# A change to a kernel

A Trainium2 kernel in raw Bass. Each change is traced through the code before it is run; then its result is given, and at the end why.

## The inputs

From the reference program:

~~~python
kernel_name = 'mk_decoder_postln_d1_seqx_r8_5c6ec9'
~~~

The reference program's inputs, by name, type and shape:

~~~text
x: float32 [16, 64, 256]
ctx_1024: float32 [16, 64, 128]
L0_attn_Wq: float32 [256, 256]
L0_attn_Wk: float32 [256, 256]
L0_attn_Wv: float32 [256, 256]
L0_attn_Wo: float32 [256, 256]
L0_attn_Wbeta: float32 [256, 16]
L0_attn_ln_w: float32 [16, 16]
L0_attn_ln_b: float32 [16, 16]
L0_attn_Wg1: float32 [256, 16]
L0_attn_Wg2: float32 [16, 256]
L0_attn_norm_w: float32 [256]
L0_xattn_Wq: float32 [256, 2048]
L0_xattn_Wk: float32 [128, 2048]
L0_xattn_Wv: float32 [128, 2048]
L0_xattn_Wo: float32 [2048, 256]
L0_xattn_gq: float32 [128]
L0_xattn_gk: float32 [128]
L0_ffn_w_gate_up: float32 [1408, 256]
L0_ffn_w_down: float32 [256, 704]
~~~

## The kernel

This version passes the check below. Parts that the changes do not touch are left out, as marked.

~~~python
from contextlib import ExitStack
import concourse.bass as bass
from concourse import mybir
F32 = mybir.dt.float32
BF16 = mybir.dt.bfloat16
ALU = mybir.AluOpType
ACT = mybir.ActivationFunctionType
AX = mybir.AxisListType
P = 128
B, T, D = 16, 64, 256
H, DH, C = 16, 16, 16
NCH = T // C
KT = D // P
XH, XD, CD = 16, 128, 128
FF = 704
NT = B * T // P
CW = KT * B * C
G = KT * B
# ... lines 19 to 21 left out
FP = FF // 2
ROUND = 12582912.0
TTT_EPS, RMS_EPS, LN_EPS, Q_EPS = 1e-6, 1e-5, 1e-5, 1e-8
BANK = 512
GW = 2 * C + 32
NKU = 2 * XH
LT = NT - 1
KEY_PLACES = [(1, 2), (2, 2, 1, 1, 2, 1), (2, 2, 1, 1, 2, 1), (2, 3, 4, 2)]
def decoder_block(nc, x, ctx_in, Wq, Wk, Wv, Wo, Wbeta, ln_w, ln_b, Wg1, Wg2, norm_w,
                  XWq, XWk, XWv, XWo, gq, gk, w1_in, w2_in, out):
    stack = ExitStack()
    with stack:
        slab_words = 53200
        stack.enter_context(nc.sbuf_tensor("slab", [P, slab_words], F32))
        base = nc.sbuf_base - slab_words * 4
        cursor = [0]
        at_of = {}
        def place(name, words, dtype=F32, parts=P, over=None):
            n = words if dtype == F32 else words * 2
            if over:
                at_of[name] = at_of[over]
                return nc.alloc_sbuf_tensor_at(name, [parts, n], dtype, offset=base + at_of[over] * 4)
            at_of[name] = cursor[0]
            t = nc.alloc_sbuf_tensor_at(name, [parts, n], dtype, offset=base + cursor[0] * 4)
            cursor[0] += (words + 7) // 8 * 8
            assert cursor[0] <= slab_words, (name, cursor[0])
            return t
        ident = place("ident", P)
        ident_b = place("ident_b", P // 2, BF16)
        ones = place("ones", P)
        mask_h = place("mask_h", 32)
        tri = place("tri", C)
        eps_t = place("eps_t", 8)
        mhalf = place("mhalf", 16)
        gqs = place("gqs", 8)
        gks = place("gks", 8)
        ctx2 = place("ctx2", B * CD)
        mvo = place("mvo", XH * D)
        w1t = place("w1t", KT * FF, BF16)
        w2t = place("w2t", NK2 * D // 2, BF16)
        s1 = place("s1", 2 * FF)
        s2 = place("s2", D)
        wo = place("wo", KT * D)
        ogt = place("ogt", KT * B * T)
# ... lines 66 to 71 stand in the diff
        w2n = place("w2n", KT * FF)
        xwv = place("xwv", XH * XD)
        xwo = place("xwo", XH * D)
        assert cursor[0] <= kt_at + 6 * XH * P
        cursor[0] = kt_at + 6 * XH * P
        xt = place("xt", KT * B * T)
        xwvt = place("xwvt", XH * CD)
        assert cursor[0] <= after_kt
        cursor[0] = at_of["ctx2"] + G * (C + 32)
        ksq3 = place("ksq3", BANK)
        assert cursor[0] <= at_of["mvo"]
        cursor[0] = after_kt
        ak = place("ak", G * (C + 32), over="ctx2")
        ttt_at = cursor[0]
        at_of["kq"] = cursor[0]
        cursor[0] += NCH * G * 2 * C
        xn = place("xn", NT * D, over="kq")
        xwk = place("xwk", XH * XD)
        ctxt = place("ctxt", B * T)
        krow = place("krow", BANK, over="ctxt")
        pR = place("pR", NCH * CW)
        onehot = place("onehot", 64)
        kinv = place("kinv", P)
        idt_at = at_of["kinv"] - at_of["kq"]
        kqi = place("kqi", 2 * idt_at, over="kq")
        kq, idt = kqi[:, 0:NCH * G * 2 * C], kqi[:, idt_at:idt_at + 32]
        qbR = place("qbR", NCH * CW)
        sgR = place("sgR", NCH * CW)
        negeta = place("negeta", NCH * G)
        wR, wb, w2R = (place(n, KT * 32) for n in ("wR", "wb", "w2R"))
        nwc = place("nwc", KT * 32)
        chain_at = cursor[0]
# ... lines 104 to 109 left out
        wg2 = place("wg2", D)
        bgt = place("bgt", B * T)
        ss = place("ss", NCH * G)
        sd = place("sd", NCH * G)
        diag = place("diag", NW1 * P)
        w2q = place("w2q", KT * FF // 2, BF16)
        prelim_end = cursor[0]
        cursor[0] = chain_at
        khR, sq, gwx, xh = (place(n, w) for n, w in (("khR", CW), ("sq", CW), ("gwx", 2 * CW), ("xh", CW)))
        gw, gx = gwx[:, 0:CW], gwx[:, CW:2 * CW]
        dd = place("dd", CW, over="khR")
        uR = place("uR", CW, over="sq")
        us_ = place("us_", CW, over="gwx")
        ub = place("ub", 2 * CW)
        st = place("st", 2 * CW)
        sup = place("sup", CW)
        m12 = place("m12", 2 * G)
        m1, m2 = m12[:, 0:G], m12[:, G:2 * G]
        vs, sdc, rs, rn = (place(n, G) for n in ("vs", "sdc", "rs", "rn"))
        qhR, osq, oR = (place(n, CW) for n in ("qhR", "osq", "oR"))
        ovs, osd, ors = (place(n, G) for n in ("ovs", "osd", "ors"))
        cursor[0] = max(cursor[0], prelim_end)
        cursor[0] += 80
        kb = place("kb", 2 * CW)
# ... lines 134 to 139 stand in the diff
        ksq = (ksq0, ksq1, ksq2, ksq3)
        cursor[0] = at_of["wR"]
        rr = place("rr", D)
        assert cursor[0] <= chain_at
        cursor[0] = chain_at
        qt = place("qt", XH * P)
        pr = place("pr", 2 * XH * T)
        assert cursor[0] <= at_of["sup"]
        late = {}
        for n, w in (("pt", XH * T), ("x2", 3 * D), ("st6", 8), ("mv", 8), ("rstd", 8), ("am", 8), ("inv", 8),
                     ("sx", 8 * 3), ("sh", 16), ("qf", D), ("yd", D), ("x3", 2 * D)):
            late[n] = place(n, w)
        xq = place("xq", D // 2, BF16)
        xqt = place("xqt", KT * P // 2, BF16)
        hqt = place("hqt", NK2 * P // 2, BF16)
        rkb = place("rkb", 2 * XH * T)
        assert at_of["rkb"] == at_of["kb"] and XH * T == 2 * CW
        pt, x2, st6, mv, rstd, am, inv, sx, sh, qf, yd, x3 = late.values()
        cursor[0] = at_of["kq"] + NT * D
        x1t = place("x1t", 2 * KT * P)
        qsq = place("qsq", 2 * BANK)
        qsum = place("qsum", 2 * P)
        rw = place("rw", D)
        assert cursor[0] <= at_of["xwk"]
        cxp = place("cxp", XH * P)
        gs = place("gs", FF)
        assert cursor[0] <= at_of["pR"]
        xwq = []
        for n, at in enumerate((at_of["pR"], at_of["qbR"], at_of["sgR"], at_of["pR"] + KT * BANK)):
            cursor[0] = at
            xwq.append(place("xwq%d" % n, KT * BANK))
        cursor[0] = at_of["qbR"] + KT * BANK
        us = place("us", FF)
        assert cursor[0] <= at_of["sgR"]
        cursor[0] = at_of["sgR"] + KT * BANK
        sg = place("sg", FF)
        hq = place("hq", FF // 2, BF16)
        qraw_ss, rq, mx, sm, rsm = (place(n, XH) for n in ("qss", "rq", "mx", "sm", "rsm"))
        assert cursor[0] <= at_of["wR"]
        ps = stack.enter_context(nc.psum_tensor("ps", [P, 8 * BANK], F32))
        def bank(n, w=BANK, at=0):
            return ps[:, n * BANK + at:n * BANK + at + w]
        kroot = nc.dram_tensor("kroot", [2, B // 2, XH, T], F32).ap()
        kscale = nc.dram_tensor("kscale", [B, XH * T], F32).ap()
        sems = {}
        def sem(name):
            if name not in sems:
                sems[name] = stack.enter_context(nc.semaphore(name))
            return sems[name]
        def groups(ap, w):
            return ap.rearrange("p (g w) -> p g w", w=w)
        def spread(ap, n, w):
            return ap.rearrange("p (g o) -> p g o", o=1).broadcast_to([P, n, w])
        def per_feature(ap):
            return ap.rearrange("p (a o w) -> p a o w", o=1, w=32).broadcast_to([P, KT, B // 2, 32])
        def chunk4(ap):
# ... lines 196 to 201 stand in the diff
        def kq_half(t, c, hh):
            return kq_g[:, t, (c * KT + hh) * B:(c * KT + hh + 1) * B]
        def chunk_half(t, c, hh):
            return groups(t[:, (c * KT + hh) * B * C:(c * KT + hh + 1) * B * C], C)
        def feature_half(t, hh):
            return t[:, :].rearrange("p (c a b s) -> p a c b s", c=NCH, a=KT, b=B)[:, hh]
        EARLY = (slice(0, 2), slice(2, NT))
        def of_tiles(t, w, part):
            n = CW // KT // NT // w
            return t[:, 0:KT * NT * n * w].rearrange("p (a g w) -> p a g w", a=KT, w=w)[:, :, part.start * n:part.stop * n]
        def sums_of(t, part):
            return t[:, 0:G].rearrange("p (a g) -> p a g", a=KT)[:, :, 2 * part.start:2 * part.stop]
        def unit_of(n):
            return divmod(n, XH)
        jobs = []
        def job(kind, *key, by):
            jobs.append((kind, key, by))
        for n in range(4):
            job("xt", n, by="act" if n % 2 == 0 else "dve")
        for half in range(2):
            for hh in range(KT):
                job("k", hh, half, by="dve")
        for kind, by in (("q", "act"), ("v", "act")):
# ... lines 225 to 253 left out
        def pipeline():
            for i in range(-2, LT):
                yield i, i >= 0, i >= 1, i >= 2, i >= 3, i >= -1, i + 2 < NT
# ... lines 257 to 296 left out
        def _(sp):
            def load(dst, src, name):
                sp.dma_start(dst, src).then_inc(sem("ld_" + name), 16)
# ... lines 300 to 310 left out
            for j in range(4):
                src = ln_w.rearrange("h e -> (h e)").rearrange("(o a j w) -> o j a w", o=1, j=4, w=32)[:, j]
                load(wR[32 * j:32 * j + 32, :].rearrange("p (a w) -> p a w", w=32), src.broadcast_to([32, KT, 32]), "vec")
# ... lines 314 to 347 left out
            def load_xwq(qn):
                load(xwq[qn][:, :].rearrange("p (k n) -> p k n", k=KT),
                     XWq[:, qn * BANK:(qn + 1) * BANK].rearrange("(k p) n -> p k n", p=P), "xwq%d" % qn)
# ... lines 351 to 368 left out
            for i in range(NT + 3):
                if i >= 3:
                    t = i - 3
                    sp.wait_ge(sem("x3_ready"), t + 1)
                    sp.dma_start(o[t * P:(t + 1) * P, :], x3[:, (t % 2) * D:(t % 2 + 1) * D]).then_inc(sem("stored%d" % (t % 2)), 16)
                if i + 2 < NT:
                    scale_rows(i + 2)
            sp.wait_ge(sem("stored0"), 16 * (NT // 2))
            sp.wait_ge(sem("stored1"), 16 * (NT // 2))
        @block.tensor
        def _(pe):
            mm = nc.tensor.matmul
            def wait(pair):
                pe.wait_ge(*pair)
            def open_job(kind, *key):
                n = index_of[(kind, key)]
                if n >= 8:
                    wait(emptied_by(bank_left(n)))
                return job_banks[n]
            def done(ins):
                ins.then_inc(sem("job_done"), 1)
            def tiles(h):
                for g in range(h * B, (h + 1) * B):
                    for j in range(4):
# ... lines 393 to 401 stand in the diff
                              kq[part, col:col + C], start=True, stop=True)
                last.then_inc(sem("a_done"), 1)
            def with_identity(part, col):
                gap = idt_at - col
# ... lines 406 to 412 stand in the diff
                    if c < NCH - 1:
                        out, moving = ps[part, g * GW:(g + 1) * GW], with_identity(part, col)
                    else:
                        out, moving = ps[part, g * GW:g * GW + 2 * C], kq[part, col:col + 2 * C]
                    last = mm(out, st[part, g * 32:(g + 1) * 32], moving, start=g % (BANK // GW) == 0, stop=False,
                              skip_group_check=True)
                last.then_inc(sem("kh_done"), 1)
            def own_terms(c, h):
                pe.wait_ge(sem("at_ready"), c + 1)
                pe.wait_ge(sem("kbr_ready"), c + 1)
                pe.wait_ge(sem("ub_ready"), 4 * (2 * c + h + 1))
                w = C + 32 if c < NCH - 1 else C
                for g, j, part in tiles(h):
                    last = mm(ps[part, g * GW + C:g * GW + C + w], ub[part, g * 32:(g + 1) * 32],
                              ak[part, g * (C + 32):g * (C + 32) + w],
                              start=c == 0 and g % (BANK // GW) == 0, stop=True, skip_group_check=True)
                last.then_inc(sem("mg_done"), 1)
            pe.wait_ge(sem("consts"), 2)
            for n in range(4):
                half, kt_ = n // 2, n % 2
                if kt_ == 0:
                    pe.wait_ge(sem("ld_x%d" % half), 64)
                bk = open_job("xt", n)
                for t in range(4):
# ... lines 437 to 439 left out
            def projected(kind, w, hh, half):
                bk = open_job(kind, hh, half)
                for k in range(KT):
                    last = mm(bank(bk), w[:, k * D + hh * P:k * D + (hh + 1) * P],
                              xt[:, k * B * T + half * BANK:k * B * T + (half + 1) * BANK], start=k == 0, stop=k == KT - 1)
# ... lines 445 to 457 left out
            for half in range(2):
                bk = open_job("beta", half)
                for k in range(KT):
                    last = mm(bank(bk), wbg[:, k * P:(k + 1) * P],
                              xt[:, k * B * T + half * BANK:k * B * T + (half + 1) * BANK], start=k == 0, stop=k == KT - 1)
# ... lines 463 to 472 left out
            for hh in range(KT):
                for half in range(2):
                    bk = open_job("gate", hh, half)
                    done(mm(bank(bk), wg2[:, hh * P:(hh + 1) * P], bgt[:, half * BANK:(half + 1) * BANK], start=True, stop=True))
# ... lines 477 to 486 left out
            for n in range(3):
                bk = open_job("s1", n)
                w = min(BANK, NW1 * P - n * BANK)
                last = mm(bank(bk, w), ones[:, :], diag[:, n * BANK:n * BANK + w], start=True, stop=True)
# ... lines 491 to 503 left out
            for n in range(8):
                bk = open_job("mvo", n)
                for t in range(2):
                    h = n * 2 + t
                    last = mm(bank(bk, D, t * D), xwvt[:, h * CD:(h + 1) * CD], xwo[:, h * D:(h + 1) * D], start=True, stop=True)
# ... lines 509 to 515 left out
            done(mm(bank(bk, D), ones[:, :], diag[:, 0:D], start=True, stop=True))
# ... lines 517 to 529 left out
            def warm(bk, n):
                for _ in range(n):
                    mm(bank(bk), ident_b[:, :], w1t[:, 0:BANK], start=True, stop=True)
            def key_sum(n):
                half, h = unit_of(n)
                rows = slice(32 * (h % 4), 32 * (h % 4) + 32)
# ... lines 536 to 539 left out
                mm(bank(5)[rows, :], onehot[:, at:at + 32], ksq[n % 4][:, :], start=n < 4, stop=n >= NKU - 4,
                   skip_group_check=True).then_inc(sem("k_summed"), 1)
            def key_unit(n):
                if n == 0:
                    pe.wait_ge(sem("ld_xwk"), 16)
                if n < NKU:
# ... lines 546 to 548 left out
                    mm(bank(6 + n % 2), xwk[:, h * XD:(h + 1) * XD], ctxt[:, half * BANK:(half + 1) * BANK], start=True, stop=True)\
# ... lines 550 to 579 left out
            def open_turn(kind, i, n=0):
# ... lines 581 to 585 left out
                elif bk < 2:
                    pe.wait_ge(sem("q_copied"), 4 * NT)
                    pe.wait_ge(sem("q_squared"), 4 * NT)
                elif bk < 6:
                    pe.wait_ge(sem("s_read"), NT)
# ... lines 591 to 593 left out
            def q_quarter(i, qn):
# ... lines 595 to 602 left out
                for t in range(4):
                    for k in range(KT):
                        last = mm(bank(n % 2, P, t * P), xwq[qn][:, k * BANK + t * P:k * BANK + (t + 1) * P],
# ... lines 606 to 612 left out
            def square_sums(i, half):
                bk = open_tp("qsum", i, half)
                for j in range(2):
                    n = 4 * i + 2 * half + j
                    pe.wait_ge(sem("q_squared"), n + 1)
                    for t in range(4):
                        last = mm(ps[32 * t:32 * t + 32, bk * BANK:bk * BANK + P], onehot[:, 31 - j:63 - j],
                                  qsq[:, j * BANK + t * P:j * BANK + (t + 1) * P], start=j == 0, stop=j == 1)
                last.then_inc(sem("tp_done"), 1)
            def sums_by_token(i):
# ... lines 623 to 625 left out
                for half in range(2):
                    last = mm(bank(bk, XH // 2, half * XH // 2), qsum[:, half * P:(half + 1) * P], pick, start=True, stop=True)
                last.then_inc(sem("tp_done"), 1)
            def p_transpose(i):
                pe.wait_ge(sem("p_ready"), i + 1)
                for n in range(2):
                    bk = open_tp("pt", i, n)
                    for t in range(4):
                        col = (i % 2) * XH * T + (n * 4 + t) * P
                        last = nc.tensor.transpose(bank(bk, P, t * P), pr[:, col:col + P], ident[:, :])
                    last.then_inc(sem("tp_done"), 1)
            def scores(i, heads):
# ... lines 638 to 640 left out
                for h in heads:
                    for b2 in range(2):
                        last = mm(ps[b2 * T:(b2 + 1) * T, 4 * BANK + h * T:4 * BANK + (h + 1) * T],
# ... lines 644 to 647 left out
            def context_sum(i, n):
# ... lines 649 to 654 left out
                rows = slice(odd * T, odd * T + T)
                b = 2 * i + b2
                turn_done(mm(bank(bk), ctx2[rows, b * CD:(b + 1) * CD],
                             pt[rows, :].rearrange("p (h q) -> p h q", q=P)[:, :, b2 * T:(b2 + 1) * T], start=True, stop=True))
            def attention_out(i, heads):
                for h in heads:
# ... lines 661 to 663 left out
                    last = mm(bank(turn_banks[turn_of[("y", i, 0)]], D), context_of(i)[:, h * P:(h + 1) * P],
# ... lines 665 to 674 left out
            def gate_up(i, pieces):
                pe.wait_ge(sem("tp_evac"), tp_of[("xqt", i, 0)] + 1)
                for n in pieces:
                    bk = open_turn("gu", i, n)
                    col = (n % 2) * FF + (n // 2) * FP
                    for k in range(KT):
                        last = mm(bank(bk, FP), xqt[:, k * P:(k + 1) * P], w1t[:, k * 2 * FF + col:k * 2 * FF + col + FP],
# ... lines 682 to 691 left out
            def ffn_down(i):
                pe.wait_ge(sem("tp_evac"), tp_of[("hqt", i, 0)] + 1)
                bk = open_turn("down", i)
                for k in range(NK2):
                    w = P if k < NK2 - 1 else FFL
                    last = mm(bank(bk, D), hqt[0:w, k * P:(k + 1) * P], w2t[0:w, k * D:(k + 1) * D], start=k == 0, stop=k == NK2 - 1)
                turn_done(last)
            def ttt_out(i):
# ... lines 700 to 703 left out
                for k in range(KT):
                    last = mm(bank(bk, D), ogt[:, k * B * T + i * P:k * B * T + (i + 1) * P], wo[:, k * D:(k + 1) * D],
# ... lines 706 to 817 left out
        def _(act):
# ... lines 819 to 834 left out
            for n in range(0, 4, 2):
                bk = job_at("xt", n)
                emptied(A(xt_view(n), bank(bk).rearrange("p (b c s) -> p b c s", b=B, c=2), ACT.Copy))
            for hh in range(KT):
                for half in range(2):
                    bk = job_at("q", hh, half)
                    o = kq[:, :].rearrange("p (c a b t s) -> p c a t b s", c=NCH, a=KT, b=B, t=2)
                    for c in range(2):
                        ins = A(o[:, half * 2 + c, hh, 1], bank(bk, CW // 2, c * (CW // 2)).rearrange("p (b s) -> p b s", s=C), ACT.Silu)
                    emptied(ins)
            act.wait_ge(sem("k_sumsq"), 1)
            act.wait_ge(sem("consts"), 2)
            A(sd[:, :], ss[:, :], ACT.Sqrt, bias=eps_t[:, 0:1], scale=1.0).then_inc(sem("k_root"), 1)
            def chunk_halves(t, hh, half):
                return t[:, half * 2 * CW:(half + 1) * 2 * CW].rearrange("p (c a w) -> p c a w", c=2, a=KT)[:, :, hh]
            act.wait_ge(sem("wb_ready"), 2)
            for hh in range(KT):
                for half in range(2):
                    bk = job_at("v", hh, half)
                    emptied(A(chunk_halves(qbR, hh, half), bank(bk).rearrange("p (c w) -> p c w", c=2), ACT.Identity,
                              bias=wb[:, 3 * KT + hh:3 * KT + hh + 1], scale=wb[:, 2 * KT + hh:2 * KT + hh + 1]))
            for half in range(2):
                bk = job_at("beta", half)
                A(bgt[:, half * BANK:(half + 1) * BANK], bank(bk), ACT.Copy).then_inc(sem("bg_copied"), 1)
            for half in range(2):
                bk = job_at("beta", half)
                emptied(A(tmp1[:, half * BANK:(half + 1) * BANK], bank(bk), ACT.Sigmoid))
# ... lines 862 to 870 stand in the diff
                      ACT.Copy, scale=mask_of(h)).then_inc(sem("kb_ready"), 1)
            act.wait_ge(sem("ld_gain"), 32)
            act.wait_ge(sem("ld_nw"), 16 * KT)
            act.wait_ge(sem("ld_wo"), 16)
            for k in range(KT):
                A(wo[:, k * D:(k + 1) * D], wo[:, k * D:(k + 1) * D], ACT.Copy, scale=nwc[:, k:k + 1]).then_inc(sem("wo_scaled"), 1)
# ... lines 877 to 883 stand in the diff
            for hh in range(KT):
                for half in range(2):
                    bk = job_at("gate", hh, half)
                    emptied(A(chunk_halves(tmp1, hh, half), bank(bk).rearrange("p (c w) -> p c w", c=2), ACT.Sigmoid))
            for n in range(4):
                bk = job_at("xwvt", n)
                emptied(A(xwvt[:, n * BANK:(n + 1) * BANK], bank(bk), ACT.Copy))
            for n in range(3):
                bk = job_at("s1", n)
                w = min(BANK, NW1 * P - n * BANK)
                emptied(A(s1[:, n * BANK:n * BANK + w], bank(bk, w), ACT.Copy))
            for n in range(4):
                bk = job_at("w1t", n)
                k, part = n // 2, n % 2
                lo, hi = (0, 6) if part == 0 else (6, NW1)
                emptied(A(w1t[:, (k * NW1 + lo) * P:(k * NW1 + hi) * P], bank(bk).bitcast(BF16)[:, 0:(hi - lo) * P], ACT.Copy))
            k_blocks(1)
            for n in range(8):
                bk = job_at("mvo", n)
                emptied(A(mvo[:, n * BANK:(n + 1) * BANK], bank(bk), ACT.Copy))
            bk = job_at("s2", 0)
            emptied(A(s2[:, :], bank(bk, D), ACT.Copy))
            bk = job_at("w2t", 0)
            emptied(A(w2t[:, 0:3 * D], bank(bk).bitcast(BF16)[:, 0:3 * D], ACT.Copy))
            bk = job_at("w2t", 1)
            A(w2t[:, 3 * D:5 * D], bank(bk).bitcast(BF16)[:, 0:2 * D], ACT.Copy)
            emptied(A(w2t[0:FFL, 5 * D:6 * D], bank(bk)[0:FFL, :].bitcast(BF16)[:, 2 * D:3 * D], ACT.Copy))
            act.wait_ge(sem("q_terms"), KT * NCH)
            for hh in range(KT):
                o = feature_half(tmp1, hh)
                A(o, o, ACT.Copy, scale=wb[:, hh:hh + 1]).then_inc(sem("g_scaled"), 1)
            def key_unit(n):
                if n < NKU:
# ... lines 917 to 922 left out
                    A(o, bank(6 + n % 2).rearrange("p (i t) -> p i t", t=P), ACT.Copy, scale=gks[:, 1:2]).then_inc(sem("key_emptied"), 1)
                if n in (XH + 1, NKU):
# ... lines 925 to 928 left out
                    A(krow[:, :], bank(5), ACT.Sqrt, bias=eps_t[:, 1:2], scale=1.0 / XD).then_inc(sem("k_rooted"), 1)
            def root_of(src, dst, ready, n, done):
                act.wait_ge(sem(ready), n)
                A(dst, src, ACT.Sqrt, bias=eps_t[:, 0:1], scale=1.0 / DH).then_inc(sem(done), 1)
            def state_root(c, h):
                own = slice(h * B, (h + 1) * B)
# ... lines 935 to 944 left out
                A(of_tiles((osq, st)[n], 32, part), of_tiles(oR, 32, part), ACT.Square).then_inc(sem("o_squared"), 1)
            def gated_part_root(n):
                part = EARLY[n]
                act.wait_ge(sem("ovs_ready"), 2 * NCH - 2 + n)
                A(sums_of(osd, part), sums_of(ovs, part), ACT.Sqrt, bias=eps_t[:, 0:1], scale=1.0 / DH).then_inc(sem("osd_ready"), 1)
            def output_root(n):
                root_of(ovs[:, :], osd[:, :], "ovs_ready", n, "osd_ready")
            def last_root(n):
                part = EARLY[n // 2]
                act.wait_ge(sem("last_sums"), n + 1)
                A(sums_of(sdc, part), sums_of(vs, part), ACT.Sqrt, bias=eps_t[:, 0:1], scale=1.0 / DH).then_inc(sem("last_sd"), 1)
            units = iter(range(NKU + 1))
            def keys(n):
                for _ in range(n):
                    key_unit(next(units))
            keys(KEY_PLACES[0][0])
            A(eps_t[:, 2:3], eps_t[:, 1:2], ACT.Sqrt)
            keys(KEY_PLACES[0][1])
            for c in range(1, NCH):
                places = KEY_PLACES[c]
                state_root(c, 0)
                if c >= 2:
                    output_root(2 * c - 2)
# ... lines 968 to 977 stand in the diff
                if c < NCH - 1:
                    gated_square(c - 1)
                    keys(places[-1])
            gated_part_square(0)
            last_root(0)
            gated_part_root(0)
            keys(1)
            last_root(1)
            keys(places[-1] - 1)
            last_root(2)
            gated_part_square(1)
            def turn(kind, i, n=0):
                at = turn_of[(kind, i, n)]
                act.wait_ge(sem("turn_done"), at + 1)
                return turn_banks[at]
            def freed(ins):
                ins.then_inc(sem("turn_act"), 1)
            def q_copy(i, qn):
                n = 4 * i + qn
                act.wait_ge(sem("q_done"), n + 1)
                if qn == 0 and i >= 1:
                    act.wait_ge(sem("sc_done"), i)
                A(qt[:, qn * BANK:(qn + 1) * BANK], bank(n % 2), ACT.Copy).then_inc(sem("q_copied"), 1)
            def q_square(i, qn):
# ... lines 1002 to 1005 left out
                A(qsq[:, (n % 2) * BANK:(n % 2 + 1) * BANK], bank(n % 2), ACT.Square).then_inc(sem("q_squared"), 1)
# ... lines 1007 to 1009 left out
            def tp_out(kind, i, n=0):
                at = tp_of[(kind, i, n)]
                src = bank(2 + at % 2)
                act.wait_ge(sem("tp_done"), at + 1)
                if kind == "qsum":
                    ins = A(qsum[:, n * P:(n + 1) * P], src[:, 0:P], ACT.Copy)
                elif kind == "qss":
                    if i >= 1:
                        act.wait_ge(sem("rq_ready"), i)
                    if 1 <= i < LT:
                        ins = A(qraw_ss[:, :], src[:, 0:XH], ACT.Copy)
                    else:
                        ins = A(qraw_ss[:, :], src[:, 0:XH], ACT.Sqrt, bias=eps_t[:, 1:2], scale=1.0 / XD)
                elif kind == "pt":
                    ins = A(pt[:, n * BANK:(n + 1) * BANK], src, ACT.Copy)
                elif kind == "xqt":
                    ins = A(xqt[:, :], src.bitcast(BF16)[:, 0:KT * P], ACT.Copy)
                elif kind == "hqt":
                    o = src.bitcast(BF16)
                    A(hqt[:, 0:(NK2 - 1) * P], o[:, 0:(NK2 - 1) * P], ACT.Copy)
                    ins = A(hqt[0:FFL, (NK2 - 1) * P:NK2 * P], o[0:FFL, (NK2 - 1) * P:NK2 * P], ACT.Copy)
                else:
                    if i >= 2:
                        act.wait_ge(sem("q_done"), 4 * (i - 2) + 4)
                    ins = A(x1t[:, (i % 2) * D:(i % 2 + 1) * D], src[:, 0:D], ACT.Copy)
                ins.then_inc(sem("tp_evac"), 1)
            def context_out(i, n):
                b2, odd = n // 2, n % 2
                bk = turn("cp", i, n)
                if n == 0 and i == LT:
                    act.wait_ge(sem("sc_done"), NT)
# ... lines 1041 to 1043 left out
                freed(A(o, bank(bk).rearrange("p (h q) -> p h q", q=T), ACT.Copy))
# ... lines 1045 to 1047 left out
            def exp_p(i):
                act.wait_ge(sem("z_ready"), i + 1)
                z = pr[:, (i % 2) * XH * T:(i % 2 + 1) * XH * T]
                A(z, z, ACT.Exp, scale=XD ** -0.5).then_inc(sem("e_ready"), 1)
            def silu(i, n):
                act.wait_ge(*turn_emptied("gu", i, 2 * n))
                A(sg[:, n * FP:(n + 1) * FP], gs[:, n * FP:(n + 1) * FP], ACT.Silu, scale=sx[:, 8 * (i % 3):8 * (i % 3) + 1])\
# ... lines 1055 to 1136 left out
            norm_root(3 * NT - 2)
# ... lines 1138 to 1143 left out
            norm_root(3 * NT)
        @block.vector
        def _(dve):
# ... lines 1147 to 1152 left out
            def emptied(ins):
                ins.then_inc(sem("prep_dve"), 1)
            def job_at(kind, *key):
                n = index_of[(kind, key)]
                dve.wait_ge(sem("job_done"), n + 1)
                return job_banks[n]
            ffn_weights = {"w1": (w1n, NW1, D, w1q, slice(0, NW1)), "w2": (w2n, KT, FF, w2q, slice(NW1, NW1 + KT))}
            def weights_scale(name):
                src, n, w, q, at = ffn_weights[name]
                dve.wait_ge(sem("ld_" + name), 16)
                step(V.tensor_reduce(winv[:, at], groups(src[:, 0:n * w], w), AX.X, ALU.max, apply_absolute_value=True))
                step(V.tensor_scalar(wsc[:, at], winv[:, at], 1.0 / 127.0, Q_EPS, ALU.mult, ALU.max))
                V.reciprocal(winv[:, at], wsc[:, at]).then_inc(sem(name + "_scale"), 1)
            def weights_rounded(name):
                src, n, w, q, at = ffn_weights[name]
                dve.wait_ge(sem(name + "_scaled"), 1)
                V.tensor_scalar(q[:, 0:n * w], src[:, 0:n * w], ROUND, ROUND, ALU.add, ALU.subtract).then_inc(sem(name + "q_ready"), 1)
            for n in range(1, 4, 2):
                bk = job_at("xt", n)
                half, k = n // 2, n % 2
                o = xt[:, k * B * T:(k + 1) * B * T].rearrange("p (c b s) -> p b c s", c=NCH, b=B)[:, :, half * 2:half * 2 + 2]
                emptied(V.tensor_copy(o, bank(bk).rearrange("p (b c s) -> p b c s", b=B, c=2)))
            def row_major(t, hh, half):
# ... lines 1176 to 1181 stand in the diff
            for half in range(2):
                for hh in range(KT):
                    bk = job_at("k", hh, half)
                    emptied(V.transpose(row_major(kR, hh, half), bank(bk).rearrange("p (c w) -> p c w", c=2)))
            nk = sum(1 for j in jobs[:index_of[("k", (1, 1))] + 1] if j[2] == "dve")
            dve.wait_ge(sem("prep_dve"), nk)
            step(V.tensor_tensor(tmp1[:, :], kR[:, :], kR[:, :], ALU.mult))
            V.tensor_reduce(ss[:, :], groups(tmp1[:, :], DH), AX.X, ALU.add).then_inc(sem("k_sumsq"), 1)
            dve.wait_ge(sem("ld_wb"), 16)
            dve.wait_ge(sem("ld_wg"), 16)
            for k in range(KT):
                o = wbg[:, k * P:(k + 1) * P].rearrange("p (m r a) -> p m r a", r=DH // KT, a=KT)
                V.tensor_copy(o, wbeta[:, k * H:(k + 1) * H].rearrange("p (a m o) -> p m o a", a=KT, o=1)
                              .broadcast_to([P, H // KT, DH // KT, KT])).then_inc(sem("wbg_ready"), 1)
                dve.wait_ge(sem("wbg_ready"), 2 * k + 1)
                V.tensor_copy(o[:, :, 1], wg1[:, k * DH:(k + 1) * DH].rearrange("p (m a) -> p m a", a=KT)).then_inc(sem("wbg_ready"), 1)
            dve.wait_ge(sem("k_sumsq"), 1)
            weights_scale("w1")
            weights_scale("w2")
            dve.wait_ge(sem("k_root"), 1)
            step(V.reciprocal(ss[:, :], sd[:, :]))
            V.tensor_tensor(groups(kR[:, :], DH), groups(kR[:, :], DH), spread(ss[:, :], NCH * G, DH), ALU.mult)\
                .then_inc(sem("k_rows"), 1)
            dve.wait_ge(sem("k_rows"), 1)
            V.transpose(kq_g[:, 0], kR[:, :]).then_inc(sem("k_feat"), 1)
# ... lines 1207 to 1214 left out
            def p_rows(c):
                for hh in range(KT):
                    o = chunk_half(qbR, c, hh)
                    V.scalar_tensor_tensor(out=o, in0=kq_half(0, c, hh), scalar=wb[:, hh:hh + 1], in1=o,
                                           op0=ALU.mult, op1=ALU.add).then_inc(sem("p_feat"), 1)
                dve.wait_ge(sem("p_feat"), KT * (c + 1))
                own = slice(c * CW, (c + 1) * CW)
                V.transpose(pR[:, own], qbR[:, own]).then_inc(sem("p_rows"), 1)
            p_rows(0)
            ak_g = groups(ak[:, :], C + 32)
            def kb_rows(c):
                dve.wait_ge(sem("kb_ready"), 2 * (c + 1))
# ... lines 1227 to 1230 left out
                V.transpose(ak_g[:, :, C:C + 32], groups(kb[:, :], 32)).then_inc(sem("kbr_ready"), 1)
            def a_masked(c):
                dve.wait_ge(sem("a_done"), 2 * (c + 1))
                m = tri[:, :].rearrange("p (o s) -> p o s", o=1).broadcast_to([P, G, C])
                V.tensor_tensor(ak_g[:, :, 0:C], groups(bank(4), C), m, ALU.mult).then_inc(sem("at_ready"), 1)
            def half_bank(h, lo, hi):
                return ps[:, h * B * GW:(h + 1) * B * GW].rearrange("p (g w) -> p g w", w=GW)[:, :, lo:hi]
# ... lines 1238 to 1241 left out
            def state_read(c, h):
                dve.wait_ge(sem("kh_done"), 2 * (c - 1) + h + 1)
                step(V.transpose(half_of(khR, h, C), half_bank(h, 0, C)))
                step(V.tensor_tensor(half(sq, h), half(khR, h), half(khR, h), ALU.mult))
                V.tensor_reduce(half(vs, h, B), groups(half(sq, h), DH), AX.X, ALU.add).then_inc(sem("vs_ready"), 1)
            def chain(c, h):
                at = c * CW + h * CW // 2
                p = pR[:, at:at + CW // 2]
                ne = negeta[:, c * G + h * B:c * G + (h + 1) * B]
                gwx_h = half(gwx, h, CW)
                gw, gx = gwx_h[:, 0:CW // 2], gwx_h[:, CW // 2:CW]
                m12_h = half(m12, h, G)
                m1, m2 = m12_h[:, 0:B], m12_h[:, B:G]
# ... lines 1255 to 1260 left out
                step(V.tensor_tensor(gw, gw, p, ALU.add))
                step(V.tensor_tensor(gx, gw, x, ALU.mult))
                V.tensor_tensor(n, r, ne, ALU.mult)
                step(V.tensor_reduce(m12_h, groups(gwx_h, DH), AX.X, ALU.add))
                step(V.scalar_tensor_tensor(out=groups(d, DH), in0=spread(m1, B, DH), scalar=-1.0 / DH,
                                            in1=groups(gw, DH), op0=ALU.mult, op1=ALU.add))
                step(V.tensor_tensor(groups(gx, DH), groups(x, DH), spread(m2, B, DH), ALU.mult))
                step(V.scalar_tensor_tensor(out=d, in0=gx, scalar=-1.0 / DH, in1=d, op0=ALU.mult, op1=ALU.add))
                step(V.tensor_tensor(groups(u, DH), groups(d, DH), spread(n, B, DH), ALU.mult))
                V.stream_shuffle(usw, u, [(n + C) % 32 for n in range(32)]).then_inc(sem("u_swapped"), 1)
                dve.wait_ge(sem("mg_done"), 2 * (c - 1) + h + 1)
                u_blocks(c, h)
            def ub_part(h, m, odd):
                o = half(ub, h, CW).rearrange("p (m o h e) -> p o h m e", o=2, h=2, e=DH)[:, odd, m]
                src = half(uR if m == odd else us_, h).rearrange("p (m h e) -> p h m e", h=2, e=DH)[:, m]
                V.tensor_scalar(o, src, mask_of(m), None, ALU.mult).then_inc(sem("ub_ready"), 1)
# ... lines 1277 to 1287 left out
            def first_chains():
# ... lines 1289 to 1292 left out
                n = both_halves(lambda h: V.tensor_reduce(m12[:, h * G:h * G + B], p_half(h), AX.X, ALU.add))
                both_halves(lambda h: V.tensor_scalar(half(rn, h, B), negeta[:, h * B:(h + 1) * B], TTT_EPS ** -0.5, None, ALU.mult))
                dve.wait_ge(sem("dve_step"), n)
                n = both_halves(lambda h: V.scalar_tensor_tensor(out=groups(half(dd, h), DH), in0=spread(m12[:, h * G:h * G + B], B, DH),
                                                                 scalar=-1.0 / DH, in1=p_half(h), op0=ALU.mult, op1=ALU.add))
# ... lines 1298 to 1301 left out
                for h in range(2):
                    V.stream_shuffle(half(us_, h), half(uR, h), [(n + C) % 32 for n in range(32)]).then_inc(sem("u_swapped"), 1)
                for h in range(2):
                    u_blocks(0, h)
            def output_terms():
                dve.wait_ge(sem("prep_act"), emptied_by(index_of[("gate", (1, 1))])[1])
                for hh in range(KT):
                    for c in range(NCH):
                        V.scalar_tensor_tensor(out=chunk_half(sgR, c, hh), in0=kq_half(1, c, hh), scalar=wb[:, KT + hh:KT + hh + 1],
                                               in1=chunk_half(tmp1, c, hh), op0=ALU.add, op1=ALU.mult).then_inc(sem("q_terms"), 1)
# ... lines 1312 to 1317 left out
            def after_own_terms(c, h):
                dve.wait_ge(sem("mg_done"), 2 * c + h + 1)
                V.transpose(half_of(qhR, h, C), half_bank(h, C, 2 * C)).then_inc(sem("qh_read"), 1)
                if c < NCH - 1:
                    own = slice(h * CW, (h + 1) * CW)
                    dve.wait_ge(sem("qh_read"), 2 * c + h + 1)
                    V.transpose(groups(st[:, own], 32), half_bank(h, 2 * C, GW)).then_inc(sem("s_ready"), 1)
            def output_sums(n):
                dve.wait_ge(sem("o_squared"), n)
                V.tensor_reduce(ovs[:, :], groups(osq[:, :], DH), AX.X, ALU.add).then_inc(sem("ovs_ready"), 1)
# ... lines 1328 to 1331 left out
            def mean_square(x):
                step(V.tensor_tensor(osq[:, :], x, x, ALU.mult))
                V.tensor_reduce(ovs[:, :], groups(osq[:, :], DH), AX.X, ALU.add).then_inc(sem("ovs_ready"), 1)
            def out_normed():
                step(V.tensor_tensor(groups(oR[:, :], DH), groups(qhR[:, :], DH), spread(ors[:, :], G, DH), ALU.mult))
            def out_gated(c):
                own = slice(c * CW, (c + 1) * CW)
                dve.wait_ge(sem("out_terms"), 2)
                step(V.tensor_tensor(oR[:, :], oR[:, :], sgR[:, own], ALU.mult))
                V.tensor_tensor(oR[:, :], oR[:, :], qbR[:, own], ALU.add).then_inc(sem("og_ready"), 1)
                dve.wait_ge(sem("og_ready"), c + 1)
            def out_c(c):
                step(V.tensor_tensor(groups(oR[:, :], DH), groups(oR[:, :], DH), spread(ors[:, :], G, DH), ALU.mult))
# ... lines 1345 to 1348 left out
            def gated_part(n):
                part, own = EARLY[n], slice((NCH - 2) * CW, (NCH - 1) * CW)
# ... lines 1351 to 1353 left out
                V.tensor_tensor(o, o, of_tiles(qbR[:, own], 32, part), ALU.add).then_inc(sem("og_ready"), 1)
# ... lines 1355 to 1394 left out
            def gated_sums(n):
                part = EARLY[n]
                dve.wait_ge(sem("o_squared"), 2 * NCH - 2 + n)
                V.tensor_reduce(sums_of(ovs, part), of_tiles((osq, st)[n], DH, part), AX.X, ALU.add).then_inc(sem("ovs_ready"), 1)
# ... lines 1399 to 1407 left out
            def last_square(src, n):
                part = EARLY[n // 2]
                x = of_tiles(src, DH, part)
                step(V.tensor_tensor(of_tiles(xh, DH, part), x, x, ALU.mult))
                V.tensor_reduce(sums_of(vs, part), of_tiles(xh, DH, part), AX.X, ALU.add).then_inc(sem("last_sums"), 1)
            def last_scale(src, n):
# ... lines 1414 to 1418 left out
                step(V.tensor_tensor(of_tiles(sup, DH, part), of_tiles(src, DH, part), r, ALU.mult))
            def last_gate(n):
                part, own = EARLY[n // 2], slice((NCH - 1) * CW, NCH * CW)
# ... lines 1422 to 1424 left out
                step(V.tensor_tensor(o, o, of_tiles(qbR[:, own], 32, part), ALU.add))
# ... lines 1426 to 1447 left out
            def norm_stats(src):
                step(V.bn_stats(st6[:, 0:6], src))
# ... lines 1450 to 1454 left out
            def norm_apply(dst, src):
                dve.wait_ge(sem("rstd_ready"), norms[0])
                return V.tensor_scalar(dst, src, mv[:, 0:1], rstd[:, 0:1], ALU.subtract, ALU.mult)
            def absmax(src, col=0):
                return V.tensor_reduce(am[:, col:col + 1], src, AX.X, ALU.max, apply_absolute_value=True)
            def rounded(dst, src, scale_to, col=0):
                step(V.tensor_scalar(scale_to, am[:, col:col + 1], 1.0 / 127.0, Q_EPS, ALU.mult, ALU.max))
                step(V.reciprocal(inv[:, col:col + 1], scale_to))
                step(V.tensor_scalar(dst[0], src, inv[:, col:col + 1], ROUND, ALU.mult, ALU.add))
                return V.tensor_scalar(dst[1], dst[0], ROUND, None, ALU.subtract)
            def quantise(dst, src, scale_to):
                step(absmax(src))
                return rounded(dst, src, scale_to)
            def sh_of(t):
                return sh[:, 8 * (t % 2):8 * (t % 2) + 1]
            def x3_stats(t):
                step(V.scalar_tensor_tensor(out=rr[:, :], in0=yd[:, :], scalar=sh_of(t), in1=x2[:, (t % 3) * D:(t % 3 + 1) * D],
                                            op0=ALU.mult, op1=ALU.add))
# ... lines 1473 to 1498 left out
            def scores_out(i):
                z = z_of(i)
                s = ps[:, 4 * BANK:6 * BANK]
# ... lines 1502 to 1507 left out
                step(V.tensor_reduce(mx[:, :], groups(z, T), AX.X, ALU.max))
# ... lines 1509 to 1516 left out
            def p_sums(i):
                dve.wait_ge(sem("e_ready"), i + 1)
                step(V.tensor_reduce(sm[:, :], groups(z_of(i), T), AX.X, ALU.add))
# ... lines 1520 to 1524 left out
            def y_stats(t):
                bk = turn("y", t)
                freed(V.tensor_tensor(rr[:, :], bank(bk, D), xn[:, t * D:(t + 1) * D], ALU.add), "y", t)
# ... lines 1528 to 1537 left out
            for i, cur, prev, last2, last3, nxt, nxt2 in pipeline():
# ... lines 1539 to 1546 left out
                if nxt2:
                    bk = turn("wo", i + 2)
                    freed(V.tensor_tensor(rw[:, :], bank(bk, D), xn[:, (i + 2) * D:(i + 3) * D], ALU.add), "wo", i + 2)
# ... lines 1550 to 1609 left out
            dve.wait_ge(sem("hq_ready"), NT - 1)
# ... lines 1611 to 1624 left out
        def _(pool):
# ... lines 1626 to 1641 left out
            step(GP.memset(kb[:, 0:2 * P], 1.0))
            o = kb[:, 0:P].rearrange("p (j h s) -> p j h s", j=4, h=2)
            step(GP.affine_select(out=o, in_=o, compare_op=ALU.is_ge, fill=0.0, base=0,
                                  pattern=[[-32, 4], [-16, 2], [0, C]], channel_multiplier=1))
            step(GP.affine_select(out=o, in_=o, compare_op=ALU.is_ge, fill=0.0, base=C - 1,
                                  pattern=[[32, 4], [16, 2], [0, C]], channel_multiplier=-1))
            o = kb[:, P:2 * P].rearrange("p (m c) -> p m c", c=C)
            step(GP.affine_select(out=o, in_=o, compare_op=ALU.is_ge, fill=0.0, base=0,
                                  pattern=[[-16, 8], [0, C]], channel_multiplier=1))
            step(GP.affine_select(out=o, in_=o, compare_op=ALU.is_ge, fill=0.0, base=0,
                                  pattern=[[16, 8], [1, C]], channel_multiplier=-1))
# ... lines 1653 to 1671 left out
            def inverse_root():
                norms[0] += 1
                pool.wait_ge(sem("var_ready"), norms[0])
                step(GP.tensor_scalar(rstd[:, 1:2], mv[:, 1:2], LN_EPS, None, ALU.add))
                GP.tensor_tensor(rstd[:, 0:1], rstd[:, 1:2], mhalf[:, 0:1], ALU.pow).then_inc(sem("rstd_ready"), 1)
            pool.wait_ge(sem("o_feat"), NCH)
            for i, cur, prev, last2, last3, nxt, nxt2 in pipeline():
# ... lines 1679 to 1684 left out
                if cur and i > 0:
                    z = pr[:, (i % 2) * XH * T:(i % 2 + 1) * XH * T]
                    pool.wait_ge(sem("tp_evac"), tp_of[("qss", i, 0)] + 1)
                    step(GP.tensor_scalar(rq[:, :], qraw_ss[:, :], 1.0 / XD, RMS_EPS, ALU.mult, ALU.add))
# ... lines 1689 to 1724 left out
~~~

## The check

Each version is built for the chip and then run in the instruction-level simulator with its race detector on. The run must end, and the outputs must be finite and agree with the reference within bounds. A version can fail by a data race, a semaphore race, a deadlock, NaN or inf, wrong values, a read of memory that it has not written, or a refusal by the build. The simulator fills memory that was never written with NaN and refuses most reads of bytes that still belong to an earlier tile. The race detector takes semaphore waits and drains, with what follows from them, as order. Queue order serves between TensorE's matmuls and transposes, except in the row-tile case below; on another engine it does not order a compute instruction's write after an earlier compute instruction's read, whatever the distance. It also counts as data races, when nothing orders them, two engines on one PSUM bank and 32-partition quadrant, reads included; two matmuls from different row tiles of one tiling mode into one bank and quadrant; and two Pool instructions in which different Q7 cores both read or both write the same 16 partitions, the cores being counted from each operand's start partition. A wait on an engine's compute instruction covers its earlier compute instructions. Most reads of SBUF or PSUM bytes last written under another tensor's name are refused, padding included.

## Change 1, to the kernel above

~~~diff
--- before.py
+++ after.py
@@ -66,6 +66,8 @@
         kt_at = cursor[0]
         kt = place("kt", XH * B * T)
         after_kt = cursor[0]
+        cursor[0] = kt_at + (NT - 2) * XH * P
+        kbq = place("kbq", 2 * XH * P)
         cursor[0] = kt_at
         w1n = place("w1n", NW1 * D)
         w1q = place("w1q", NW1 * D // 2, BF16)
@@ -134,6 +136,7 @@
         wsc = place("wsc", 16)
         winv = place("winv", 16)
         ksq0, ksq1 = (place(n, BANK) for n in ("ksq0", "ksq1"))
+        mask_q = place("mask_q", 4 * C)
         cursor[0] = at_of["ors"] + G
         ksq2 = place("ksq2", BANK)
         assert cursor[0] <= at_of["kb"]
@@ -196,6 +199,7 @@
             return ap.rearrange("p (a b w) -> p a b w", a=KT, w=32)
         def half_feature(ap, h):
             return ap[:, h * 32:(h + 1) * 32].rearrange("p (o w) -> p o w", o=1).broadcast_to([P, B // 2, 32])
+        kbq_f = kbq[:, :].rearrange("p (f x) -> p f x", f=2)[:, :, XH * P // 2:XH * P]
         def mask_of(h):
             return mask_h[:, h * C:h * C + 1]
         kq_g = kq[:, :].rearrange("p (g t s) -> p t g s", t=2, s=C)
@@ -393,9 +397,21 @@
                         yield g, j, slice(32 * j, 32 * j + 32)
             def scores_ttt(c, h):
                 if h == 0:
-                    pe.wait_ge(sem("kb_ready"), 2 * (c + 1))
+                    if c < 2:
+                        pe.wait_ge(sem("kb_ready"), 2 * (c + 1))
+                    else:
+                        pe.wait_ge(sem("kbq_ready"), 4 * (c - 1))
                     if c >= 1:
                         pe.wait_ge(sem("at_ready"), c)
+                if c >= 2:
+                    for g in range(B):
+                        for part in (slice(0, 64), slice(64, P)):
+                            col = ((c * G + h * B + g) * 2 + 1) * C
+                            out = 4 * BANK + (h * B + g) * C
+                            last = mm(ps[part, out:out + C], kbq_f[part, h, g * 64:(g + 1) * 64],
+                                      kq[part, col:col + C], start=True, stop=True)
+                    last.then_inc(sem("a_done"), 1)
+                    return
                 for g, j, part in tiles(h):
                     col = ((c * G + g) * 2 + 1) * C
                     last = mm(ps[part, 4 * BANK + g * C:4 * BANK + (g + 1) * C], kb[part, g * 32:(g + 1) * 32],
@@ -406,7 +422,7 @@
                 return kqi[part, col:col + 2 * gap].rearrange("p (t x) -> p t x", x=gap)[:, :, 0:32]
             def state_products(c, h):
                 if c == 1 and h == 0:
-                    pe.wait_ge(sem("masks"), 3)
+                    pe.wait_ge(sem("masks"), 4)
                 pe.wait_ge(sem("s_ready"), 2 * (c - 1) + h + 1)
                 for g, j, part in tiles(h):
                     col = (c * G + g) * 2 * C
@@ -862,9 +878,17 @@
             for n in range(2):
                 bk = job_at("ctxt", n)
                 emptied(A(ctxt[:, n * BANK:(n + 1) * BANK], bank(bk), ACT.Copy))
+            def k_quads(c):
+                act.wait_ge(sem("masks"), 4)
+                if c >= 3:
+                    act.wait_ge(sem("a_done"), 2 * c)
+                src = kq_g[:, 0, c * G:(c + 1) * G].rearrange("p (f g) s -> p f g s", f=2)
+                for r in range(4):
+                    A(kbq_f.rearrange("p f (g r s) -> p r f g s", r=4, s=C)[:, r], src, ACT.Copy,
+                      scale=mask_q[:, r * C:r * C + 1]).then_inc(sem("kbq_ready"), 1)
             def k_blocks(c):
                 if c >= 1:
-                    act.wait_ge(sem("a_done"), 2 * c)
+                    act.wait_ge(sem("a_done"), 4)
                     act.wait_ge(sem("kbr_ready"), c)
                 for h in range(2):
                     A(kb[:, :].rearrange("p (g h s) -> p h g s", h=2, s=C)[:, h], kq_g[:, 0, c * G:(c + 1) * G],
@@ -877,7 +901,7 @@
             A(gks[:, 1:2], gks[:, 0:1], ACT.Copy, scale=gqs[:, 0:1]).then_inc(sem("gains"), 1)
             act.wait_ge(sem("gains"), 1)
             act.wait_ge(sem("consts"), 2)
-            act.wait_ge(sem("masks"), 3)
+            act.wait_ge(sem("masks"), 4)
             act.wait_ge(sem("k_feat"), 1)
             k_blocks(0)
             act.wait_ge(sem("tmp_free"), 1)
@@ -968,10 +992,12 @@
                 output_square(c - 1)
                 keys(places[0])
                 if c < NCH - 1:
-                    k_blocks(c + 1)
+                    k_quads(c + 1)
                 keys(places[1])
                 output_root(2 * c - 1)
                 state_root(c, 1)
+                if c < NCH - 1:
+                    k_blocks(c + 1)
                 for n in places[2:-2]:
                     keys(n)
                 keys(places[-2])
@@ -1176,6 +1202,7 @@
                 return t[:, half * 2 * CW:(half + 1) * 2 * CW].rearrange("p (c a w) -> p c a w", c=2, a=KT)[:, :, hh]
             dve.wait_ge(sem("mask_parts"), 1)
             V.tensor_reduce(mask_h[:, :], kb[:, 0:P].rearrange("p (j w) -> p w j", w=32), AX.X, ALU.add).then_inc(sem("masks"), 1)
+            V.tensor_reduce(mask_q[:, :], kb[:, 0:P].rearrange("p (j w) -> p w j", w=4 * C), AX.X, ALU.add).then_inc(sem("masks"), 1)
             dve.wait_ge(sem("consts"), 2)
             V.tensor_reduce(idt[:, :], ident[:, :].rearrange("p (j w) -> p w j", w=32), AX.X, ALU.add).then_inc(sem("masks"), 1)
             V.tensor_reduce(tri[:, :], kb[:, P:2 * P].rearrange("p (j w) -> p w j", w=C), AX.X, ALU.add).then_inc(sem("masks"), 1)
~~~

### Trace

1. Hunks in order.
- Layout: `kbq`, 2·16·128 = 4096 words, at `kt_at + 6*XH*P`.
- Layout: `mask_q`, 64 words, after `ksq1`.
- `kbq_f`: view [P, 2, 1024] of `kbq`.
- `scores_ttt`: for c < 2 waits on `kb_ready`, else on `kbq_ready` at 4(c-1). For c >= 2 it issues 64-partition matmuls into bank 4 and one `a_done` per half.
- `state_products`: `masks` 3 to 4.
- New `k_quads(c)`: waits on `masks` 4 and, for c >= 3, on `a_done` 2c. Four Copies, four `kbq_ready`.
- `k_blocks`: the `a_done` wait goes from `2 * c` to the constant 4.
- ACT prep: `masks` 3 to 4.
- ACT chunk loop: `k_quads(c + 1)` takes the old place of `k_blocks(c + 1)`, which moves after `state_root(c, 1)`.
- DVE: a reduce into `mask_q` adds one `masks` increment.

2. Space. Sizes: B=16, T=64, D=256, C=16, NCH=4, KT=2, CW=512, G=32. FF=704 gives NW1=11 and NK2=6, as `s1` of 2·FF words and the `w2t` slices agree with. Up to `ogt` the words sum to 12952 = `kt_at`; `after_kt` = 29336. Then kq 4096, xwk 2048, ctxt 1024, pR 2048, onehot 64, kinv 128, qbR 2048, sgR 2048, negeta 128, wR/wb/w2R 192 and nwc 64 give `chain_at` = 43224. The assert `at_of["rkb"] == at_of["kb"]` fixes kb: qt 2048 + pr 2048 + late 2896 + xq, xqt and hqt 640 = 7632, so kb = 50856. After it come kb 1024, wsc 16, winv 16, ksq0/ksq1 1024, mask_q 64: the top is 53000 words = 212000 bytes, against 53200 words = 212800 bytes. It fits. `rkb` ends at 52904, below `mask_q` at 52936, so the mask is not overwritten by it.

3. Does `kbq` harm `xt` or `xwvt`? Its bytes are exactly `xt` (2048 words) and `xwvt` (2048). `kbq_f` uses words 1024..2047 of each half. `k_quads(2)` would run in the chunk loop, after ACT has passed `job_at("mvo", n)` for all n, and mvo matmuls are the `xwvt` readers. The projections that read `xt` come earlier on PE and are emptied earlier. The order holds there through `job_done`.

4. Does `kbq` meet `kt` keys? Tiles 6 and 7, heads 8..15, belong to units 24..31. `KEY_PLACES` runs 3, 9 and 9 units before c = 3, so units 0..20; c = 3 starts at 21 and reaches 24 inside `keys(places[1])`. Whether PE issues `scores_ttt(3, 1)` ahead of that key matmul sits in left-out lines 550 to 579, so nothing is claimed on it.

5. `mask_q` values. `kb[:, 0:P]` holds 1 where p//16 equals the 16-column block. Folding with w=64 sums blocks r and r+4, so `mask_q[:, r*C]` is 1 where (p//16) % 4 == r. It is read from `kb` under its own name, before `k_blocks(0)`, which waits on `masks` 4. All three printed waits use 4, the full count. A left-out wait at 3 cannot be judged, but `tri` in `a_masked` is covered anyway: `a_done` follows `kb_ready`, which follows ACT's `masks` 4.

6. Quad products. For g, h and a 64-row part, the stationary slice has column r·16+s, nonzero only on 16-block r. The result row 64q+16r+s equals the old 32j+16h+s, and `out` = 4·BANK+(h·16+g)·16 matches. `start=True, stop=True` per matmul is a single-matmul group; nothing accumulates. Row tile 0 writes quadrants 0 and 1, row tile 64 quadrants 2 and 3, so they share none; the Trainium skill's TensorE tiling facts allow 64×64 tiles. Earlier 32-row writes of bank 4 are separated by the `at_ready` wait at h == 0. This place holds.

7. `k_quads` waits. c=2: no `a_done`; the buffer is fresh. c=3: `a_done` >= 6, which is scores 0, 1 and 2, each two increments. `kbq_ready` reaches 4, then 8, and PE asks 4, then 8. The numbers agree. Copy shapes are [P,2,16,16] on both sides, with a [P,1] scale.

8. `k_blocks` wait. The quoted line is `act.wait_ge(sem("a_done"), 4)` under `if c >= 1`. For the moved calls, c=2 and c=3, 4 is the last 32-row read of `kb` by scores (c = 0 and 1), which is enough. But which calls exist? `k_blocks(0)` in ACT prep, then a bare `k_blocks(1)` between the w1t and mvo loops, then c=2 and 3 in the chunk loop. So c=1 also meets the constant. Can `a_done` be 4 at that call?

9. Count by hand. `k_blocks(0)`: no wait on `a_done`, two increments, `kb_ready` = 2. PE `scores_ttt(0, 0)` asks `kb_ready` >= 2: passes, and with (0, 1) `a_done` = 2. PE `scores_ttt(1, 0)` takes the c < 2 branch: `pe.wait_ge(sem("kb_ready"), 2 * (c + 1))` = 4. The third and fourth increments of `kb_ready` come from the two Copies inside `k_blocks(1)`. Those stand behind ACT's wait for `a_done` >= 4, and the third and fourth increments of `a_done` come from `scores_ttt(1, 0)` and `(1, 1)`. The old value, 2·1 = 2, was met by chunk 0 alone.

10. Could something else raise either count? DVE `kb_rows(c)` waits `kb_ready` 2(c+1) and `a_masked(c)` waits `a_done` 2(c+1), both matching exactly two per chunk. The quad path's `a_done` increments start at c=2, behind `scores_ttt(1)` on PE and behind `kbq_ready`, whose `k_quads(2)` is behind `k_blocks(1)` on ACT. No escape: ACT stops at `k_blocks(1)`, never empties the mvo jobs, and PE, however its omitted order runs, can never finish chunk 1's scores. The cycle is closed on every schedule.

11. Weighing. Layout, mask values, matmul geometry and quad counts hold. The one unsettled place, kt units against `kbq` reads at c = 3, lies far behind the stop. The circular wait at `k_blocks(1)` is certain and comes during preparation. No earlier race or refusal shows up in the printed lines. The forecast is a deadlock: ACT waiting for `a_done` 4 while only 2 can arrive, and PE waiting for `kb_ready` 4 while only 2 can arrive.

Verdict before the run: it deadlocks (chance of passing: 2 in 100).

### Result

The version deadlocked.

~~~text
DeadlockException: Deadlock detected!
simulate(): machine quiescent with 7 timeline(s) still parked — deadlock:
  Core 0: PE waits for ACT, ACT waits for PE.
  Core 0: PE is stuck at I-579 (EventSemaphore, just before kernel.py:417): kb_ready (Sem145) is 2 and must be >= 4. ACT I-3551 (Activation, kernel.py:894) would add 1, but comes 1 instruction after I-3550, where ACT is stuck; 5 more instructions would add to it.
  Core 0: ACT is stuck at I-3550 (EventSemaphore, just before kernel.py:894): a_done (Sem146) is 2 and must be >= 4. PE I-643 (Matmult, kernel.py:417) would add 1, but comes 64 instructions after I-579, where PE is stuck; 5 more instructions would add to it.
  Core 0: DVE is stuck at I-4309 (StreamTranspose, kernel.py:1347): mg_done (Sem116) is 0 and must be >= 1. PE I-791 (Matmult, kernel.py:442) would add 1, but comes 204 instructions after I-579, where PE is stuck; 7 more instructions would add to it.
  Core 0: SP is stuck at I-204 (DMACopy, kernel.py:303): mg_done (Sem116) is 0 and must be >= 4. PE I-791 (Matmult, kernel.py:442) would add 1, but comes 204 instructions after I-579, where PE is stuck; 7 more instructions would add to it.
  Core 0: PL is stuck at I-5334 (EventSemaphore, just before kernel.py:1702): o_feat (Sem159) is 0 and must be >= 4. DVE I-4434 (StreamTranspose, kernel.py:1373) would add 1, but comes 70 instructions after I-4309, where DVE is stuck; 5 more instructions would add to it.
~~~

## Trying a fix

Steps 8 and 9 found it. ACT I-3550 wants `a_done` 4 in `k_blocks(1)`; PE I-579 wants `kb_ready` 4; both hold 2. The constant suits only c = 2 and 3, so a repair can ask 2 at c = 1 and keep 4 later.

~~~diff
--- before.py
+++ after.py
@@ -889,5 +889,5 @@
             def k_blocks(c):
                 if c >= 1:
-                    act.wait_ge(sem("a_done"), 4)
+                    act.wait_ge(sem("a_done"), min(2 * c, 4))
                     act.wait_ge(sem("kbr_ready"), c)
                 for h in range(2):
~~~

At c = 1 the wait asks 2, which chunk 0 supplies; at c = 2 and 3 it still covers the last score reads of `kb`, while `kbr_ready` covers DVE's. Space is unchanged. Two hidden risks rest on left-out lines: DVE may want `kb_rows(c + 1)` before the sums that `state_root(c, 1)` awaits, and key unit 24 may overwrite `kbq` before chunk 3's scores. PE and DVE order likely rules out both. Chance of passing: 85 in 100.

The patched version passed the check.

The run confirms that 2, 4 and 4 for `k_blocks(1)` to `k_blocks(3)` are reachable and enough; the patched version was not run on a chip. The patch cures the fault and keeps the quad path and the moved calls. At c = 2 the wait equals the old `2 * c`; at c = 3 it is 4 in place of 6, but `k_quads(3)`, earlier on ACT, already waits for 6, so a repair did not have to keep 4 there: `2 * c` would also have served. The forecast's two risks were guesses at left-out lines; neither failed the check, though no run tested the other hunks alone.

## Why change 1 failed

The deciding rule is in the code: a wait must not need increments that are queued behind it, directly or through another engine. Before the change, `2 * c` protected `k_blocks(1)`, since it asked only for the score halves of chunks already passed.

A chip would hang too, since the Trainium skill's page "Debugging Trainium Hangs" names an unsatisfiable set of semaphore waits as a cause.

The trace in hindsight. The forecast was right, and by the real cause: steps 8 to 10 decide the case, and they hold. Step 4 rested on left-out lines: whether `scores_ttt(3, 1)` is ordered against the key units 24 to 31 that write the same bytes. Step 5 left a possible omitted `masks` wait open. The failing run stopped before chunk 3 could settle step 4. The patched version keeps the same layout and mask count and passes, so in the simulator neither place fails the check.

To carry over. When a semaphore threshold that grows with the chunk index becomes a constant, evaluate it for every call, the early ones outside the main loop included, and check that the increments it needs are not queued behind the wait itself, directly or through another engine.
